# A change to a kernel

A Trainium2 kernel in raw Bass. Each change is traced through the code before it is run; then its result is given, and at the end why.

## The inputs

From the reference program:

~~~python
kernel_name = 'mk_dlrm_tower_d1_rec_r8_2dd2ba'
~~~

The reference program's inputs, by name, type and shape:

~~~text
dense_ctx: float32 [512, 16]
ids: int32 [512, 32]
tbl_0: float32 [1000, 16]
tbl_1: float32 [1250, 16]
tbl_2: float32 [125000, 16]
tbl_3: float32 [1000, 16]
tbl_4: float32 [1000, 16]
tbl_5: float32 [1000, 16]
tbl_6: float32 [1000, 16]
tbl_7: float32 [125000, 16]
tbl_8: float32 [1000, 16]
tbl_9: float32 [12500, 16]
tbl_10: float32 [12500, 16]
tbl_11: float32 [12500, 16]
tbl_12: float32 [1000, 16]
tbl_13: float32 [1000, 16]
tbl_14: float32 [1250, 16]
tbl_15: float32 [125000, 16]
tbl_16: float32 [1250, 16]
tbl_17: float32 [1250, 16]
tbl_18: float32 [1000, 16]
tbl_19: float32 [12500, 16]
tbl_20: float32 [125000, 16]
tbl_21: float32 [12500, 16]
tbl_22: float32 [1250, 16]
tbl_23: float32 [125000, 16]
tbl_24: float32 [125000, 16]
tbl_25: float32 [125000, 16]
tbl_26: float32 [1000, 16]
tbl_27: float32 [1000, 16]
tbl_28: float32 [1250, 16]
tbl_29: float32 [1000, 16]
tbl_30: float32 [1000, 16]
tbl_31: float32 [1250, 16]
W_top1: float32 [208, 512]
b_top1: float32 [512]
W_top2: float32 [512, 256]
b_top2: float32 [256]
W_top3: float32 [256, 1]
L0_rec_W0: float32 [32, 32, 64]
L0_rec_W1: float32 [32, 64, 64]
L0_rec_W2: float32 [32, 64, 64]
~~~

## The kernel

This version passes the check below.

~~~python
from contextlib import ExitStack
import concourse.bass as bass
from concourse import mybir
B, M, D, K = 512, 32, 16, 64
P = 128
NCH = B // P
GRP = 512
PAIR = 2 * GRP
COLS = P * D
NT0 = M // 2 // 4 + 1
NT = M * K // P
TG = 4
NG = NT // TG
H1, H2 = 512, 256
RING_V = 4
RING_G = 2
RING_A = 2
PHASES = [(1, 0), (1, 1), (2, 0), (2, 1)]
POOL_TILES = {(1, 0): (7, 13), (1, 1): (3, 7, 11, 14), (2, 0): (3, 7, 11, 14), (2, 1): (5, 11)}
POOL_TILES_LAST = {(1, 0): (2, 5, 8, 11, 14), (1, 1): (2, 5, 8, 11, 14), (2, 0): (2, 5, 8, 11, 14),
                   (2, 1): (3, 6, 9, 12, 14)}
GATHERS = {(2, 1): (5, 7), (1, 0): (7, 6), (1, 1): (4, 3, 0, 0), (2, 0): (0, 0, 0, 0)}
L0_PAIR0 = [((2, 1), t) for t in (0, 2, 4, 6, 8, 10)]
L0_PAIR1 = [((1, 0), t) for t in (0, 2, 4, 6, 8, 10)]
SPLIT1, SPLIT2 = ((1, 1), 11), ((1, 1), 14)
TURN, SPREAD0, SPREAD1 = ((2, 0), 3), ((2, 0), 9), ((2, 0), 11)
SUMS = {((1, 0), 5): (0, 0), ((1, 1), 3): (0, 1), ((1, 1), 7): (1, 0), ((2, 0), 6): (1, 1),
        ((2, 1), 6): (2, 0)}
SUM_BEFORE = ((1, 0), 3)
class Counts:
    def __init__(self, pool_tiles):
        self.pool_tiles = pool_tiles
        self.vector, self.pool = {}, {}
        v = g = 0
        for ph in PHASES:
            for t in range(NT):
                self.vector[ph, t], self.pool[ph, t] = v, g
                if self.by_pool(ph, t):
                    g += 1
                else:
                    v += 1
        self.vector_total, self.pool_total = v, g
    def by_pool(self, ph, t):
        return t in self.pool_tiles[ph]
    def vector_after(self, ph, t):
        return self.vector[ph, t] + (not self.by_pool(ph, t))
    def pool_after(self, ph, t):
        return self.pool[ph, t] + self.by_pool(ph, t)
BODY, END = Counts(POOL_TILES), Counts(POOL_TILES_LAST)
VN, GN = BODY.vector_total, BODY.pool_total
AN = 2 * NT0
assert VN % RING_V == 0 and GN % RING_G == 0 and AN % RING_A == 0
assert sum(map(sum, GATHERS.values())) == M
def cin_tower(nc, ids, tables, spread, w0, w0_t, w0_diag, w0_mh, w0_hm, w1, w2, w_top1, b_top1,
              w_top2, b_top2, w_top3, dense_t, out):
    f32, bf16, i32 = mybir.dt.float32, mybir.dt.bfloat16, mybir.dt.int32
    ALU, ACT, AX = mybir.AluOpType, mybir.ActivationFunctionType, mybir.AxisListType
    ctx = ExitStack()
    with ctx:
        def sb(name, shape, dt=f32):
            return ctx.enter_context(nc.sbuf_tensor(name, shape, dt))
        def ps(name, shape, dt=f32):
            return ctx.enter_context(nc.psum_tensor(name, shape, dt))
        def sem(name):
            return ctx.enter_context(nc.semaphore(name))
        x0_dram = nc.dram_tensor("x0_dram", (NCH, 2, M, PAIR), f32, kind="Internal").ap()
        x0b = sb("x0b", [P, 2, NT, PAIR])
        w1_sb = sb("w1_sb", [P, NT, K])
        w2_sb = sb("w2_sb", [P, NT, K])
        w0_sb = sb("w0_sb", [P, NT0, K])
        spread_sb = sb("spread_sb", [P, NT0 + 1, P], bf16)
        ids_all = sb("ids_all", [P, NCH, M], i32)
        ids_sb = sb("ids_sb", [P, M], i32)
        rows = sb("rows", [P, M, D])
        parts = sb("parts", [P, D, 4, M], bf16)
        parts_t = sb("parts_t", [P, COLS], bf16)
        x0_rows = sb("x0_rows", [2 * M, PAIR])
        x_pool = sb("x_pool", [P, 2, PAIR])
        z_v = sb("z_v", [P, RING_V, PAIR])
        z_g = sb("z_g", [P, RING_G, PAIR])
        z_a = sb("z_a", [P, RING_A, PAIR])
        act_sb = sb("act_sb", [P, 2, GRP])
        d_sums = sb("d_sums", [P, 3, B])
        d_part = sb("d_part", [P, P])
        b1_sb = sb("b1_sb", [P, H1 // P])
        b2_sb = sb("b2_sb", [P, H2 // P])
        early = x0b[:, 1, :, :].rearrange("p t c -> p (t c)")
        w0_all = early[0:M, 0:M * K]
        w0_all_t = early[0:M, M * K:2 * M * K]
        w0_sum = early[0:M, 2 * M * K:2 * M * K + K]
        w0_twice = early[0:M, 2 * M * K + K:2 * M * K + 2 * K]
        w0_add = early[:, 2 * M * K + 2 * K:2 * M * K + 2 * K + (NT0 - 1) * K].rearrange("p (t k) -> p t k", k=K)
        late = x0b[:, 0, :, :].rearrange("p t c -> p (t c)")
        wt1_z = late[:, 0:3 * H1].rearrange("p (l n) -> p l n", l=3)
        wt1_d = late[0:D, 2048:2048 + H1]
        dense_sb = late[0:D, 2560:2560 + B]
        wt2 = late[:, 3072:4096].rearrange("p (t n) -> p t n", n=H2)
        wt3 = late[:, 4096:4098]
        h1 = late[:, 5120:5120 + H1 // P * B].rearrange("p (t c) -> p t c", c=B)
        h2 = late[:, 7168:7168 + H2 // P * B].rearrange("p (t c) -> p t c", c=B)
        y_sb = late[0:1, 8192:8192 + B]
        acc = ps("acc", [P, 2, GRP])
        x_ps = ps("x_ps", [P, 2, PAIR])
        q_ps = ps("q_ps", [P, PAIR])
        turned = q_ps[:, :].bitcast(bf16)
        ids_in, ids_ready = sem("ids_in"), sem("ids_ready")
        consts_in, w0_in, w1_in, w2_in, top_in = (sem(n) for n in ("consts_in", "w0_in", "w1_in", "w2_in", "top_in"))
        zero_done, w0_step, w0_ready = sem("zero_done"), sem("w0_step"), sem("w0_ready")
        gathered = sem("gathered")
        part0_done, rest1_done, part1_done = sem("part0_done"), sem("rest1_done"), sem("part1_done")
        split_done = sem("split_done")
        turn_done, parts_t_done = sem("turn_done"), sem("parts_t_done")
        spread_done, x0_rows_done = sem("spread_done"), sem("x0_rows_done")
        x0_stored = [sem(f"x0_stored_{p}") for p in range(2)]
        x0b_in = [[sem(f"x0b_in_{p}_{g}") for g in range(NG)] for p in range(2)]
        q_ready = sem("q_ready")
        z_v_made, z_g_made, z_a_made = sem("z_v_made"), sem("z_g_made"), sem("z_a_made")
        z_v_free, z_g_free, z_a_free = sem("z_v_free"), sem("z_g_free"), sem("z_a_free")
        x_ps_done = [sem(f"x_ps_done_{p}") for p in range(2)]
        x_pool_done = [sem(f"x_pool_done_{p}") for p in range(2)]
        acts_out = [sem(f"acts_out_{p}") for p in range(2)]
        acts_free = [sem(f"acts_free_{p}") for p in range(2)]
        d_part_done = sem("d_part_done")
        mlp_mm, mlp_act, y_done, y_out = sem("mlp_mm"), sem("mlp_act"), sem("y_done"), sem("y_out")
        sp_step, pool_step = sem("sp_step"), sem("pool_step")
        def q_buffer(pair, j):
            return q_ps[:, :] if (pair * NT0 + j) % 2 == 0 else x_ps[:, pair, :]
        def steps_at(hooks, ph, t):
            for at, step in hooks:
                if at == (ph, t):
                    step()
        block = ctx.enter_context(nc.Block())
        @block.sync
        def _(sp):
            def x0_round_trip(c, first):
                for p in range(2):
                    sp.wait_ge(x0_rows_done, 2 * c + p + 1)
                    sp.sem_inc(sp_step, 1)
                    sp.dma_start(x0_dram[c, p], x0_rows[M * p:M * p + M, :]).then_inc(x0_stored[p], 16)
                for p in range(2):
                    sp.wait_ge(x0_stored[p], 16 * (c + 1))
                    sp.sem_inc(sp_step, 1)
                    if first and p == 1:
                        sp.wait_ge(w0_ready, 1)
                    for g in range(NG):
                        if not first:
                            t = TG * g + TG - 1
                            sp.wait_ge(z_v_made, (c - 1) * VN + BODY.vector_after((2, p), t))
                            sp.sem_inc(sp_step, 1)
                            sp.wait_ge(z_g_made, (c - 1) * GN + BODY.pool_after((2, p), t))
                            sp.sem_inc(sp_step, 1)
                        for t in range(TG * g, TG * (g + 1)):
                            src = x0_dram[c, p, 2 * t:2 * t + 2, :]
                            src = src.rearrange("m (o n) -> m o n", o=1).to_broadcast([2, K, PAIR])
                            sp.dma_start(x0b[:, p, t, :], src).then_inc(x0b_in[p][g], 16)
            sp.dma_start(ids_all[:, :, :], ids.rearrange("(c p) f -> p c f", p=P)).then_inc(ids_in, 16)
            x0_round_trip(0, True)
            with sp.Fori(0, NCH - 1) as c:
                x0_round_trip(c + 1, False)
            sp.wait_ge(z_v_made, (NCH - 1) * VN + END.vector_after((2, 0), NT - 1))
            sp.wait_ge(z_g_made, (NCH - 1) * GN + END.pool_after((2, 0), NT - 1))
            z_rows = w_top1[0:3 * K, :].rearrange("(l k) n -> k l n", k=K)
            sp.dma_start(wt1_z[0:K, :, :], z_rows).then_inc(top_in, 16)
            sp.dma_start(wt1_z[K:P, :, :], z_rows).then_inc(top_in, 16)
            sp.dma_start(wt1_d, w_top1[3 * K:3 * K + D, :]).then_inc(top_in, 16)
            sp.dma_start(dense_sb, dense_t).then_inc(top_in, 16)
            sp.dma_start(wt2, w_top2.rearrange("(t p) n -> p t n", p=P)).then_inc(top_in, 16)
            sp.dma_start(wt3, w_top3).then_inc(top_in, 16)
            sp.wait_ge(y_done, 1)
            sp.dma_start(out.rearrange("b o -> o b"), y_sb).then_inc(y_out, 16)
            sp.wait_ge(y_out, 16)
        @block.gpsimd
        def _(pool):
            def start_gathers(c):
                if isinstance(c, int) and c == 0:
                    pool.wait_ge(ids_in, 16)
                    pool.tensor_copy(ids_sb[:, :], ids_all[:, 0, :]).then_inc(ids_ready, 1)
                    pool.wait_ge(ids_ready, 1)
                    return
                pool.wait_ge(gathered, 16 * M * c)
                pool.tensor_copy(ids_sb[:, :], ids_all[:, bass.ds(c, 1), :].rearrange("p c f -> p (c f)"))\
                    .then_inc(ids_ready, 1)
                pool.wait_ge(ids_ready, c + 1)
                pool.sem_inc(pool_step, 1)
                pool.wait_ge(split_done, c)
                pool.sem_inc(pool_step, 1)
            def gather(f):
                pool.indirect_dma_start(rows[:, f, :], None, tables[f],
                                        bass.IndirectOffsetOnAxis(ids_sb[:, f:f + 1], 0)).then_inc(gathered, 16)
            def phase(ph, c, count, field):
                layer, p = ph
                for n, t in enumerate(count.pool_tiles[ph]):
                    if field is not None:
                        for _ in range(GATHERS[ph][n]):
                            gather(field)
                            field += 1
                    if n == 0:
                        pool.wait_ge(x_pool_done[p], 2 * c + layer)
                    pool.wait_ge(x0b_in[p][t // TG], 16 * TG * (c + 1))
                    k = count.pool[ph, t]
                    pool.wait_ge(z_g_free, c * GN + k + 1)
                    pool.tensor_tensor(z_g[:, k % RING_G, :], x_pool[:, p, :], x0b[:, p, t, :],
                                       ALU.mult).then_inc(z_g_made, 1)
                return field
            def from_layer1(c, count, field):
                for ph in PHASES[:3]:
                    field = phase(ph, c, count, field)
            start_gathers(0)
            for f in range(M):
                gather(f)
            start_gathers(1)
            early_fields = sum(GATHERS[2, 1])
            for f in range(early_fields):
                gather(f)
            from_layer1(0, BODY, early_fields)
            with pool.Fori(1, NCH - 1) as c:
                start_gathers(c + 1)
                field = phase((2, 1), c - 1, BODY, 0)
                from_layer1(c, BODY, field)
            phase((2, 1), NCH - 2, BODY, None)
            from_layer1(NCH - 1, END, None)
            phase((2, 1), NCH - 1, END, None)
        @block.scalar
        def _(act):
            act.dma_start(spread_sb[:, :, :], spread.rearrange("t k p -> k t p")).then_inc(consts_in, 16)
            act.dma_start(w0_sb[:, 0:NT0 - 1, :], w0_mh.rearrange("(t p) k -> p t k", p=P)).then_inc(w0_in, 16)
            act.dma_start(w0_add, w0_hm.rearrange("(t p) k -> p t k", p=P)).then_inc(w0_in, 16)
            act.dma_start(w0_all, w0.rearrange("m h k -> m (h k)")).then_inc(w0_in, 16)
            act.dma_start(w0_all_t, w0_t.rearrange("m h k -> m (h k)")).then_inc(w0_in, 16)
            act.dma_start(w0_twice, w0_diag).then_inc(w0_in, 16)
            act.dma_start(w1_sb[:, :, :], w1.rearrange("(t p) k -> p t k", p=P)).then_inc(w1_in, 16)
            act.dma_start(w2_sb[:, :, :], w2.rearrange("(t p) k -> p t k", p=P)).then_inc(w2_in, 16)
            act.dma_start(b1_sb[:, :], b_top1).then_inc(consts_in, 16)
            act.dma_start(b2_sb[:, :], b_top2).then_inc(consts_in, 16)
            def part0(c):
                act.wait_ge(gathered, 16 * M * (c + 1))
                act.activation(parts[:, :, 0, :].rearrange("p d m -> p m d"), rows[:, :, :],
                               ACT.Copy).then_inc(part0_done, 1)
            def part1(c):
                act.wait_ge(rest1_done, c + 1)
                act.activation(parts[:, :, 1, :].rearrange("p d m -> p m d"), rows[:, :, :],
                               ACT.Copy).then_inc(part1_done, 1)
            def turn(c):
                act.wait_ge(turn_done, c + 1)
                act.activation(parts_t[:, :], turned, ACT.Copy).then_inc(parts_t_done, 1)
            def spread_half(c, p):
                act.wait_ge(spread_done, 2 * c + p + 1)
                act.activation(x0_rows[M * p:M * p + M, :], q_ps[0:M, :], ACT.Copy).then_inc(x0_rows_done, 1)
            def squares(c, p):
                for t in range(NT0):
                    n = p * NT0 + t
                    act.wait_ge(q_ready, c * AN + n + 1)
                    act.wait_ge(z_a_free, c * AN + n + 1)
                    act.activation(z_a[:, n % RING_A, :], q_buffer(p, t), ACT.Square).then_inc(z_a_made, 1)
            def evict(layer, p, c, base=None, count=None):
                if layer == 0:
                    act.wait_ge(z_a_free, RING_A + c * AN + (p + 1) * NT0)
                else:
                    act.wait_ge(z_v_free, RING_V + c * VN + count.vector_after((layer, p), NT - 1))
                if layer < 2:
                    for dst, done in ((x_ps, x_ps_done[p]), (x_pool, x_pool_done[p])):
                        for grp in range(2):
                            for half in range(2):
                                last = act.activation(
                                    dst[half * K:(half + 1) * K, p, grp * GRP:(grp + 1) * GRP],
                                    acc[grp * K:(grp + 1) * K, p, :], ACT.Relu)
                        last.then_inc(done, 1)
                act.wait_ge(acts_free[p], 3 * c + layer + 1)
                act.activation(act_sb[:, p, :], acc[:, p, :], ACT.Relu).then_inc(acts_out[p], 1)
            act.sem_inc(acts_out[1], 1)
            part0(0)
            part1(0)
            turn(0)
            spread_half(0, 0)
            spread_half(0, 1)
            squares(0, 0)
            evict(0, 0, 0)
            def chunk(c, count, last):
                squares(c, 1)
                evict(0, 1, c)
                evict(1, 0, c, count=count)
                if not last:
                    part0(c + 1)
                    part1(c + 1)
                evict(1, 1, c, count=count)
                if not last:
                    turn(c + 1)
                    spread_half(c + 1, 0)
                    spread_half(c + 1, 1)
                evict(2, 0, c, count=count)
                if not last:
                    squares(c + 1, 0)
                    evict(0, 0, c + 1)
                evict(2, 1, c, count=count)
            with act.Fori(0, NCH - 1) as c:
                chunk(c, BODY, False)
            chunk(NCH - 1, END, True)
            act.wait_ge(consts_in, 48)
            for n in range(H1 // P):
                act.wait_ge(mlp_mm, n + 1)
                act.activation(h1[:, n, :], x_ps[:, n // 2, (n % 2) * GRP:(n % 2 + 1) * GRP], ACT.Relu,
                               bias=b1_sb[:, n:n + 1]).then_inc(mlp_act, 1)
            for n in range(H2 // P):
                act.wait_ge(mlp_mm, H1 // P + n + 1)
                act.activation(h2[:, n, :], q_ps[:, n * GRP:(n + 1) * GRP], ACT.Relu,
                               bias=b2_sb[:, n:n + 1]).then_inc(mlp_act, 1)
            act.wait_ge(mlp_mm, (H1 + H2) // P + 1)
            act.activation(y_sb, acc[0:1, 0, :], ACT.Copy).then_inc(y_done, 1)
        @block.vector
        def _(dve):
            dve.memset(parts[:, :, 3, :], 0.0).then_inc(zero_done, 1)
            dve.memset(w0_sb[:, NT0 - 1, :], 0.0).then_inc(zero_done, 1)
            for p in range(2):
                dve.sem_inc(acts_free[p], 1)
            dve.wait_ge(w0_in, 80)
            w0_pairs = w0_sb[:, 0:NT0 - 1, :]
            dve.tensor_tensor(w0_pairs, w0_pairs, w0_add, ALU.add).then_inc(w0_step, 1)
            dve.tensor_tensor(w0_all, w0_all, w0_all_t, ALU.add).then_inc(w0_step, 1)
            dve.wait_ge(w0_step, 2)
            dve.tensor_scalar(w0_pairs, w0_pairs, 0.5, None, ALU.mult).then_inc(w0_step, 1)
            dve.tensor_reduce(w0_sum, w0_all.rearrange("m (h k) -> m k h", k=K), AX.X, ALU.add).then_inc(w0_step, 1)
            dve.tensor_scalar(w0_twice, w0_twice, 2.0, None, ALU.mult).then_inc(w0_step, 1)
            dve.wait_ge(w0_step, 5)
            twice = w0_sb[P - M:P, NT0 - 2, :]
            dve.tensor_scalar(twice, twice, 0.5, None, ALU.mult).then_inc(w0_step, 1)
            dve.wait_ge(zero_done, 2)
            dve.scalar_tensor_tensor(w0_sb[0:M, NT0 - 1, :], w0_sum, -0.5, w0_twice, ALU.mult,
                                     ALU.add).then_inc(w0_step, 1)
            dve.wait_ge(w0_step, 7)
            dve.sem_inc(w0_ready, 1)
            def split1(c):
                dve.wait_ge(part0_done, c + 1)
                dve.tensor_tensor(rows[:, :, :], rows[:, :, :], parts[:, :, 0, :].rearrange("p d m -> p m d"),
                                  ALU.subtract).then_inc(rest1_done, 1)
            def split2(c):
                dve.wait_ge(part1_done, c + 1)
                dve.tensor_tensor(parts[:, :, 2, :].rearrange("p d m -> p m d"), rows[:, :, :],
                                  parts[:, :, 1, :].rearrange("p d m -> p m d"),
                                  ALU.subtract).then_inc(split_done, 1)
            def sums(layer, p, c):
                n = 3 * c + layer
                dve.wait_ge(acts_out[p], n + 1 + p)
                src = act_sb[:, p, :].rearrange("p (d b) -> p b d", b=P)
                dst = d_sums[:, layer, bass.ds(c * P, P)]
                if p == 0:
                    dve.tensor_reduce(dst, src, AX.X, ALU.add).then_inc(acts_free[p], 1)
                    return
                if not (isinstance(n, int) and n == 0):
                    dve.wait_ge(d_part_done, n)
                dve.tensor_reduce(d_part[:, :], src, AX.X, ALU.add).then_inc(acts_free[p], 1)
                dve.wait_ge(acts_free[p], n + 2)
                dve.tensor_tensor(dst, dst, d_part[:, :], ALU.add).then_inc(d_part_done, 1)
            def chunk(c, count, first, last):
                hooks = [(at, lambda lp=lp: sums(*lp, c)) for at, lp in SUMS.items()]
                if not first:
                    hooks.append((SUM_BEFORE, lambda: sums(2, 1, c - 1)))
                if not last:
                    hooks += [(SPLIT1, lambda: split1(c + 1)), (SPLIT2, lambda: split2(c + 1))]
                for ph in PHASES:
                    layer, p = ph
                    for t in range(NT):
                        steps_at(hooks, ph, t)
                        if count.by_pool(ph, t):
                            continue
                        k = count.vector[ph, t]
                        if t == 0:
                            dve.wait_ge(x_ps_done[p], 2 * c + layer)
                        if count.vector[ph, TG * (t // TG)] == k:
                            dve.wait_ge(x0b_in[p][t // TG], 16 * TG * (c + 1))
                        dve.wait_ge(z_v_free, c * VN + k + 1)
                        dve.tensor_tensor(z_v[:, k % RING_V, :], x_ps[:, p, :], x0b[:, p, t, :],
                                          ALU.mult).then_inc(z_v_made, 1)
            split1(0)
            split2(0)
            chunk(0, BODY, True, False)
            with dve.Fori(1, NCH - 1) as c:
                chunk(c, BODY, False, False)
            chunk(NCH - 1, END, False, True)
            sums(2, 1, NCH - 1)
        @block.tensor
        def _(pe):
            pe.wait_ge(consts_in, 48)
            pe.wait_ge(zero_done, 2)
            ident = spread_sb[:, NT0, :]
            pe.sem_inc(z_v_free, RING_V)
            pe.sem_inc(z_g_free, RING_G)
            pe.sem_inc(z_a_free, RING_A)
            def turn_parts(c):
                pe.wait_ge(split_done, c + 1)
                for d in range(D):
                    last = pe.transpose(turned[:, d * P:(d + 1) * P], parts[:, d, :, :].rearrange("p k m -> p (k m)"), ident)
                last.then_inc(turn_done, 1)
            def spread_to(dst, j, p):
                for n in range(2):
                    cols = slice(p * PAIR + n * GRP, p * PAIR + (n + 1) * GRP)
                    last = pe.matmul(dst[:, n * GRP:(n + 1) * GRP], spread_sb[:, j, :], parts_t[:, cols],
                                     start=True, stop=True)
                return last
            def spread_x0(c, p):
                if p == 0:
                    pe.wait_ge(parts_t_done, c + 1)
                else:
                    pe.wait_ge(x0_rows_done, 2 * c + 1)
                spread_to(q_ps[:, :], NT0 - 1, p).then_inc(spread_done, 1)
            def multiply(w, z, p, start, stop):
                for grp in range(2):
                    last = pe.matmul(acc[grp * K:(grp + 1) * K, p, :], w, z[:, grp * GRP:(grp + 1) * GRP],
                                     start=start, stop=stop)
                return last
            def layer0_steps(c, p):
                def first():
                    if p == 0:
                        pe.wait_ge(x0_rows_done, 2 * (c + 1))
                    else:
                        pe.wait_ge(z_a_made, c * AN + NT0)
                    for j in range(2):
                        spread_to(q_buffer(p, j), j, p).then_inc(q_ready, 1)
                    pe.wait_ge(acts_out[p], 3 * c + 1 if p else 3 * c)
                def tile(t):
                    n = p * NT0 + t
                    pe.wait_ge(z_a_made, c * AN + n + 1)
                    if t + 2 < NT0:
                        spread_to(q_buffer(p, t + 2), t + 2, p).then_inc(q_ready, 1)
                    multiply(w0_sb[:, t, :], z_a[:, n % RING_A, :], p, t == 0, t == NT0 - 1).then_inc(z_a_free, 1)
                return [first] + [lambda t=t: tile(t) for t in range(NT0)]
            def chunk(c, count, last):
                hooks = list(zip(L0_PAIR1, layer0_steps(c, 1)))
                if not last:
                    hooks += [(TURN, lambda: turn_parts(c + 1)), (SPREAD0, lambda: spread_x0(c + 1, 0)),
                              (SPREAD1, lambda: spread_x0(c + 1, 1))]
                    hooks += zip(L0_PAIR0, layer0_steps(c + 1, 0))
                for ph in PHASES:
                    layer, p = ph
                    w = (w1_sb, w2_sb)[layer - 1]
                    for t in range(NT):
                        steps_at(hooks, ph, t)
                        if t == 0:
                            pe.wait_ge(acts_out[p], 3 * c + layer + p)
                        if count.by_pool(ph, t):
                            k = count.pool[ph, t]
                            pe.wait_ge(z_g_made, c * GN + k + 1)
                            z, used = z_g[:, k % RING_G, :], z_g_free
                        else:
                            k = count.vector[ph, t]
                            pe.wait_ge(z_v_made, c * VN + k + 1)
                            z, used = z_v[:, k % RING_V, :], z_v_free
                        multiply(w[:, t, :], z, p, t == 0, t == NT - 1).then_inc(used, 1)
            turn_parts(0)
            spread_x0(0, 0)
            spread_x0(0, 1)
            pe.wait_ge(w0_ready, 1)
            pe.wait_ge(x0_rows_done, 2)
            for j in range(2):
                spread_to(q_buffer(0, j), j, 0).then_inc(q_ready, 1)
            for step in layer0_steps(0, 0)[1:]:
                step()
            pe.wait_ge(w1_in, 16)
            pe.wait_ge(w2_in, 16)
            with pe.Fori(0, NCH - 1) as c:
                chunk(c, BODY, False)
            chunk(NCH - 1, END, True)
            pe.wait_ge(acts_out[0], 3 * NCH)
            pe.wait_ge(d_part_done, 3 * NCH)
            pe.wait_ge(top_in, 96)
            for n in range(H1 // P):
                dst = x_ps[:, n // 2, (n % 2) * GRP:(n % 2 + 1) * GRP]
                for l in range(3):
                    pe.matmul(dst, wt1_z[:, l, n * P:(n + 1) * P], d_sums[:, l, :], start=(l == 0), stop=False)
                pe.matmul(dst, wt1_d[:, n * P:(n + 1) * P], dense_sb, start=False, stop=True).then_inc(mlp_mm, 1)
            for n in range(H2 // P):
                for t in range(H1 // P):
                    pe.wait_ge(mlp_act, t + 1)
                    last = pe.matmul(q_ps[:, n * GRP:(n + 1) * GRP], wt2[:, t, n * P:(n + 1) * P], h1[:, t, :],
                                     start=(t == 0), stop=(t == H1 // P - 1))
                last.then_inc(mlp_mm, 1)
            for t in range(H2 // P):
                pe.wait_ge(mlp_act, H1 // P + t + 1)
                last = pe.matmul(acc[0:1, 0, :], wt3[:, t:t + 1], h2[:, t, :], start=(t == 0), stop=(t == H2 // P - 1))
            last.then_inc(mlp_mm, 1)
def kernel(**inputs):
    import ml_dtypes
    import numpy as np
    import concourse.bacc as bacc
    from concourse.bass_utils import run_bass_kernel_spmd
    nc = bacc.Bacc("TRN2", target_bir_lowering=False, num_devices=1)
    arrays = {}
    def give(name, a):
        a = np.ascontiguousarray(a)
        arrays[name] = a
        return nc.dram_tensor(name, a.shape, mybir.dt.from_np(a.dtype), kind="ExternalInput").ap()
    row = np.arange(M * M // 2)
    m, h = row % M, (row % M + row // M + 1) % M
    part_field = np.arange(P)[:, None] % M
    spread = [(part_field == m[i:i + P]) + 1 * (part_field == h[i:i + P]) for i in range(0, len(row), P)]
    spread += [part_field == np.arange(P) % M, np.eye(P)]
    spread = np.stack(spread).astype(ml_dtypes.bfloat16)
    w0 = np.asarray(inputs["L0_rec_W0"])
    args = [
        give("ids", np.asarray(inputs["ids"])),
        [give(f"tbl_{f}", np.asarray(inputs[f"tbl_{f}"])) for f in range(M)],
        give("spread", spread),
        give("w0", w0),
        give("w0_t", w0.transpose(1, 0, 2)),
        give("w0_diag", w0[np.arange(M), np.arange(M)]),
        give("w0_mh", w0[m, h]),
        give("w0_hm", w0[h, m]),
        give("w1", np.asarray(inputs["L0_rec_W1"]).reshape(M * K, K)),
        give("w2", np.asarray(inputs["L0_rec_W2"]).reshape(M * K, K)),
        give("w_top1", np.asarray(inputs["W_top1"])),
        give("b_top1", np.asarray(inputs["b_top1"]).reshape(-1, P).T),
        give("w_top2", np.asarray(inputs["W_top2"])),
        give("b_top2", np.asarray(inputs["b_top2"]).reshape(-1, P).T),
        give("w_top3", np.asarray(inputs["W_top3"]).reshape(-1, P).T),
        give("dense_t", np.asarray(inputs["dense_ctx"]).T),
        nc.dram_tensor("y", (B, 1), mybir.dt.float32, kind="ExternalOutput").ap(),
    ]
    cin_tower(nc, *args)
    got = run_bass_kernel_spmd(nc, [arrays], core_ids=[0])
    return got.results[0]["y"]
~~~

## The check

Each version is built for the chip and then run in the instruction-level simulator with its race detector on. The run must end, and the outputs must be finite and agree with the reference within bounds. A version can fail by a data race, a semaphore race, a deadlock, NaN or inf, wrong values, a read of memory that it has not written, or a refusal by the build. The simulator fills memory that was never written with NaN and refuses most reads of bytes that still belong to an earlier tile.

## Change 1, to the kernel above

~~~diff
--- before.py
+++ after.py
@@ -8,6 +8,7 @@
 PAIR = 2 * GRP
 COLS = P * D
 NT0 = M // 2 // 4 + 1
+NQ = NT0 - 1
 NT = M * K // P
 TG = 4
 NG = NT // TG
@@ -20,6 +21,7 @@
 POOL_TILES_LAST = {(1, 0): (2, 5, 8, 11, 14), (1, 1): (2, 5, 8, 11, 14), (2, 0): (2, 5, 8, 11, 14),
                    (2, 1): (3, 6, 9, 12, 14)}
 GATHERS = {(2, 1): (5, 7), (1, 0): (7, 6), (1, 1): (4, 3, 0, 0), (2, 0): (0, 0, 0, 0)}
+EARLY = 24
 L0_PAIR0 = [((2, 1), t) for t in (0, 2, 4, 6, 8, 10)]
 L0_PAIR1 = [((1, 0), t) for t in (0, 2, 4, 6, 8, 10)]
 SPLIT1, SPLIT2 = ((1, 1), 11), ((1, 1), 14)
@@ -79,9 +81,10 @@
         z_v = sb("z_v", [P, RING_V, PAIR])
         z_g = sb("z_g", [P, RING_G, PAIR])
         z_a = sb("z_a", [P, RING_A, PAIR])
-        act_sb = sb("act_sb", [P, 2, GRP])
-        d_sums = sb("d_sums", [P, 3, B])
+        x3 = sb("x3", [P, PAIR])
+        features = sb("features", [P, 2, B])
         d_part = sb("d_part", [P, P])
+        wt1_b = sb("wt1_b", [P, H1])
         b1_sb = sb("b1_sb", [P, H1 // P])
         b2_sb = sb("b2_sb", [P, H2 // P])
         early = x0b[:, 1, :, :].rearrange("p t c -> p (t c)")
@@ -91,9 +94,7 @@
         w0_twice = early[0:M, 2 * M * K + K:2 * M * K + 2 * K]
         w0_add = early[:, 2 * M * K + 2 * K:2 * M * K + 2 * K + (NT0 - 1) * K].rearrange("p (t k) -> p t k", k=K)
         late = x0b[:, 0, :, :].rearrange("p t c -> p (t c)")
-        wt1_z = late[:, 0:3 * H1].rearrange("p (l n) -> p l n", l=3)
-        wt1_d = late[0:D, 2048:2048 + H1]
-        dense_sb = late[0:D, 2560:2560 + B]
+        wt1_a = late[:, 0:H1]
         wt2 = late[:, 3072:4096].rearrange("p (t n) -> p t n", n=H2)
         wt3 = late[:, 4096:4098]
         h1 = late[:, 5120:5120 + H1 // P * B].rearrange("p (t c) -> p t c", c=B)
@@ -117,14 +118,17 @@
         z_v_made, z_g_made, z_a_made = sem("z_v_made"), sem("z_g_made"), sem("z_a_made")
         z_v_free, z_g_free, z_a_free = sem("z_v_free"), sem("z_g_free"), sem("z_a_free")
         x_ps_done = [sem(f"x_ps_done_{p}") for p in range(2)]
-        x_pool_done = [sem(f"x_pool_done_{p}") for p in range(2)]
         acts_out = [sem(f"acts_out_{p}") for p in range(2)]
         acts_free = [sem(f"acts_free_{p}") for p in range(2)]
+        gathered_early = sem("gathered_early")
+        top_b_in, part2_early = sem("top_b_in"), sem("part2_early")
         d_part_done = sem("d_part_done")
         mlp_mm, mlp_act, y_done, y_out = sem("mlp_mm"), sem("mlp_act"), sem("y_done"), sem("y_out")
         sp_step, pool_step = sem("sp_step"), sem("pool_step")
         def q_buffer(pair, j):
-            return q_ps[:, :] if (pair * NT0 + j) % 2 == 0 else x_ps[:, pair, :]
+            return q_ps[:, :] if (pair * NQ + j) % 2 == 0 else x_ps[:, pair, :]
+        def all_gathered(c):
+            return 16 * M * (c + 1) - 16 * EARLY
         def steps_at(hooks, ph, t):
             for at, step in hooks:
                 if at == (ph, t):
@@ -133,11 +137,16 @@
         @block.sync
         def _(sp):
             def x0_round_trip(c, first):
-                for p in range(2):
+                def store(p):
                     sp.wait_ge(x0_rows_done, 2 * c + p + 1)
                     sp.sem_inc(sp_step, 1)
                     sp.dma_start(x0_dram[c, p], x0_rows[M * p:M * p + M, :]).then_inc(x0_stored[p], 16)
+                store(0)
+                if not first:
+                    store(1)
                 for p in range(2):
+                    if first and p == 1:
+                        store(1)
                     sp.wait_ge(x0_stored[p], 16 * (c + 1))
                     sp.sem_inc(sp_step, 1)
                     if first and p == 1:
@@ -159,11 +168,7 @@
                 x0_round_trip(c + 1, False)
             sp.wait_ge(z_v_made, (NCH - 1) * VN + END.vector_after((2, 0), NT - 1))
             sp.wait_ge(z_g_made, (NCH - 1) * GN + END.pool_after((2, 0), NT - 1))
-            z_rows = w_top1[0:3 * K, :].rearrange("(l k) n -> k l n", k=K)
-            sp.dma_start(wt1_z[0:K, :, :], z_rows).then_inc(top_in, 16)
-            sp.dma_start(wt1_z[K:P, :, :], z_rows).then_inc(top_in, 16)
-            sp.dma_start(wt1_d, w_top1[3 * K:3 * K + D, :]).then_inc(top_in, 16)
-            sp.dma_start(dense_sb, dense_t).then_inc(top_in, 16)
+            sp.dma_start(wt1_a, w_top1[0:P, :]).then_inc(top_in, 16)
             sp.dma_start(wt2, w_top2.rearrange("(t p) n -> p t n", p=P)).then_inc(top_in, 16)
             sp.dma_start(wt3, w_top3).then_inc(top_in, 16)
             sp.wait_ge(y_done, 1)
@@ -177,16 +182,16 @@
                     pool.tensor_copy(ids_sb[:, :], ids_all[:, 0, :]).then_inc(ids_ready, 1)
                     pool.wait_ge(ids_ready, 1)
                     return
-                pool.wait_ge(gathered, 16 * M * c)
+                pool.wait_ge(gathered, all_gathered(c - 1))
                 pool.tensor_copy(ids_sb[:, :], ids_all[:, bass.ds(c, 1), :].rearrange("p c f -> p (c f)"))\
                     .then_inc(ids_ready, 1)
                 pool.wait_ge(ids_ready, c + 1)
                 pool.sem_inc(pool_step, 1)
                 pool.wait_ge(split_done, c)
                 pool.sem_inc(pool_step, 1)
-            def gather(f):
+            def gather(f, done=gathered):
                 pool.indirect_dma_start(rows[:, f, :], None, tables[f],
-                                        bass.IndirectOffsetOnAxis(ids_sb[:, f:f + 1], 0)).then_inc(gathered, 16)
+                                        bass.IndirectOffsetOnAxis(ids_sb[:, f:f + 1], 0)).then_inc(done, 16)
             def phase(ph, c, count, field):
                 layer, p = ph
                 for n, t in enumerate(count.pool_tiles[ph]):
@@ -195,7 +200,7 @@
                             gather(field)
                             field += 1
                     if n == 0:
-                        pool.wait_ge(x_pool_done[p], 2 * c + layer)
+                        pool.wait_ge(acts_out[p], 3 * c + layer + p)
                     pool.wait_ge(x0b_in[p][t // TG], 16 * TG * (c + 1))
                     k = count.pool[ph, t]
                     pool.wait_ge(z_g_free, c * GN + k + 1)
@@ -207,7 +212,7 @@
                     field = phase(ph, c, count, field)
             start_gathers(0)
             for f in range(M):
-                gather(f)
+                gather(f, gathered_early if f < EARLY else gathered)
             start_gathers(1)
             early_fields = sum(GATHERS[2, 1])
             for f in range(early_fields):
@@ -230,68 +235,89 @@
             act.dma_start(w0_twice, w0_diag).then_inc(w0_in, 16)
             act.dma_start(w1_sb[:, :, :], w1.rearrange("(t p) k -> p t k", p=P)).then_inc(w1_in, 16)
             act.dma_start(w2_sb[:, :, :], w2.rearrange("(t p) k -> p t k", p=P)).then_inc(w2_in, 16)
+            act.wait_ge(zero_done, 4)
+            act.dma_start(wt1_b[0:K + D, :], w_top1[P:3 * K + D, :]).then_inc(top_b_in, 16)
+            act.dma_start(features[K:K + D, 1, :], dense_t).then_inc(top_b_in, 16)
             act.dma_start(b1_sb[:, :], b_top1).then_inc(consts_in, 16)
             act.dma_start(b2_sb[:, :], b_top2).then_inc(consts_in, 16)
-            def part0(c):
-                act.wait_ge(gathered, 16 * M * (c + 1))
-                act.activation(parts[:, :, 0, :].rearrange("p d m -> p m d"), rows[:, :, :],
+            def part0(lo=0, hi=M):
+                act.activation(parts[:, :, 0, lo:hi].rearrange("p d m -> p m d"), rows[:, lo:hi, :],
                                ACT.Copy).then_inc(part0_done, 1)
-            def part1(c):
-                act.wait_ge(rest1_done, c + 1)
-                act.activation(parts[:, :, 1, :].rearrange("p d m -> p m d"), rows[:, :, :],
+            def part1(lo=0, hi=M):
+                act.activation(parts[:, :, 1, lo:hi].rearrange("p d m -> p m d"), rows[:, lo:hi, :],
                                ACT.Copy).then_inc(part1_done, 1)
-            def turn(c):
-                act.wait_ge(turn_done, c + 1)
-                act.activation(parts_t[:, :], turned, ACT.Copy).then_inc(parts_t_done, 1)
-            def spread_half(c, p):
+            def turn(c, p):
+                act.wait_ge(turn_done, 2 * c + p + 1)
+                act.activation(parts_t[:, p * PAIR:(p + 1) * PAIR], turned[:, p * PAIR:(p + 1) * PAIR],
+                               ACT.Copy).then_inc(parts_t_done, 1)
+            def save_x0(c, p, src):
                 act.wait_ge(spread_done, 2 * c + p + 1)
-                act.activation(x0_rows[M * p:M * p + M, :], q_ps[0:M, :], ACT.Copy).then_inc(x0_rows_done, 1)
+                act.activation(x0_rows[M * p:M * p + M, :], src[0:M, :], ACT.Copy).then_inc(x0_rows_done, 1)
             def squares(c, p):
                 for t in range(NT0):
                     n = p * NT0 + t
-                    act.wait_ge(q_ready, c * AN + n + 1)
                     act.wait_ge(z_a_free, c * AN + n + 1)
-                    act.activation(z_a[:, n % RING_A, :], q_buffer(p, t), ACT.Square).then_inc(z_a_made, 1)
-            def evict(layer, p, c, base=None, count=None):
+                    if t < NQ:
+                        act.wait_ge(q_ready, (c * 2 + p) * NQ + t + 1)
+                        act.activation(z_a[:, n % RING_A, :], q_buffer(p, t), ACT.Square).then_inc(z_a_made, 1)
+                    else:
+                        act.wait_ge(x0_rows_done, 2 * c + p + 1)
+                        act.activation(z_a[0:M, n % RING_A, :], x0_rows[M * p:M * p + M, :],
+                                       ACT.Square).then_inc(z_a_made, 1)
+            def evict(layer, p, c, count=None):
                 if layer == 0:
                     act.wait_ge(z_a_free, RING_A + c * AN + (p + 1) * NT0)
                 else:
                     act.wait_ge(z_v_free, RING_V + c * VN + count.vector_after((layer, p), NT - 1))
+                def relu(dst, half):
+                    for grp in range(2):
+                        last = act.activation(dst[half * K:(half + 1) * K, grp * GRP:(grp + 1) * GRP],
+                                              acc[grp * K:(grp + 1) * K, p, :], ACT.Relu)
+                    return last
                 if layer < 2:
-                    for dst, done in ((x_ps, x_ps_done[p]), (x_pool, x_pool_done[p])):
-                        for grp in range(2):
-                            for half in range(2):
-                                last = act.activation(
-                                    dst[half * K:(half + 1) * K, p, grp * GRP:(grp + 1) * GRP],
-                                    acc[grp * K:(grp + 1) * K, p, :], ACT.Relu)
-                        last.then_inc(done, 1)
+                    relu(x_ps[:, p, :], 0)
+                    relu(x_ps[:, p, :], 1).then_inc(x_ps_done[p], 1)
                 act.wait_ge(acts_free[p], 3 * c + layer + 1)
-                act.activation(act_sb[:, p, :], acc[:, p, :], ACT.Relu).then_inc(acts_out[p], 1)
+                if layer < 2:
+                    relu(x_pool[:, p, :], 0)
+                    relu(x_pool[:, p, :], 1).then_inc(acts_out[p], 1)
+                else:
+                    relu(x3, p).then_inc(acts_out[p], 1)
             act.sem_inc(acts_out[1], 1)
-            part0(0)
-            part1(0)
-            turn(0)
-            spread_half(0, 0)
-            spread_half(0, 1)
+            act.wait_ge(gathered_early, 16 * EARLY)
+            part0(0, EARLY)
+            act.wait_ge(rest1_done, 1)
+            part1(0, EARLY)
+            act.wait_ge(gathered, all_gathered(0))
+            part0(EARLY, M)
+            act.wait_ge(rest1_done, 2)
+            part1(EARLY, M)
+            turn(0, 0)
+            turn(0, 1)
+            save_x0(0, 0, x_ps[:, 1, :])
             squares(0, 0)
+            save_x0(0, 1, x_ps[:, 1, :])
             evict(0, 0, 0)
             def chunk(c, count, last):
                 squares(c, 1)
                 evict(0, 1, c)
-                evict(1, 0, c, count=count)
+                evict(1, 0, c, count)
                 if not last:
-                    part0(c + 1)
-                    part1(c + 1)
-                evict(1, 1, c, count=count)
+                    act.wait_ge(gathered, all_gathered(c + 1))
+                    part0()
+                    act.wait_ge(rest1_done, c + 3)
+                    part1()
+                evict(1, 1, c, count)
                 if not last:
-                    turn(c + 1)
-                    spread_half(c + 1, 0)
-                    spread_half(c + 1, 1)
-                evict(2, 0, c, count=count)
+                    turn(c + 1, 0)
+                    turn(c + 1, 1)
+                    save_x0(c + 1, 0, q_ps)
+                    save_x0(c + 1, 1, q_ps)
+                evict(2, 0, c, count)
                 if not last:
                     squares(c + 1, 0)
                     evict(0, 0, c + 1)
-                evict(2, 1, c, count=count)
+                evict(2, 1, c, count)
             with act.Fori(0, NCH - 1) as c:
                 chunk(c, BODY, False)
             chunk(NCH - 1, END, True)
@@ -309,7 +335,9 @@
         @block.vector
         def _(dve):
             dve.memset(parts[:, :, 3, :], 0.0).then_inc(zero_done, 1)
-            dve.memset(w0_sb[:, NT0 - 1, :], 0.0).then_inc(zero_done, 1)
+            dve.memset(w0_sb[:, NQ, :], 0.0).then_inc(zero_done, 1)
+            dve.memset(wt1_b[K:P, :], 0.0).then_inc(zero_done, 1)
+            dve.memset(features[K:P, 1, :], 0.0).then_inc(zero_done, 1)
             for p in range(2):
                 dve.sem_inc(acts_free[p], 1)
             dve.wait_ge(w0_in, 80)
@@ -328,34 +356,36 @@
                                      ALU.add).then_inc(w0_step, 1)
             dve.wait_ge(w0_step, 7)
             dve.sem_inc(w0_ready, 1)
-            def split1(c):
-                dve.wait_ge(part0_done, c + 1)
-                dve.tensor_tensor(rows[:, :, :], rows[:, :, :], parts[:, :, 0, :].rearrange("p d m -> p m d"),
+            def split1(n, lo=0, hi=M):
+                dve.wait_ge(part0_done, n)
+                dve.tensor_tensor(rows[:, lo:hi, :], rows[:, lo:hi, :],
+                                  parts[:, :, 0, lo:hi].rearrange("p d m -> p m d"),
                                   ALU.subtract).then_inc(rest1_done, 1)
-            def split2(c):
-                dve.wait_ge(part1_done, c + 1)
-                dve.tensor_tensor(parts[:, :, 2, :].rearrange("p d m -> p m d"), rows[:, :, :],
-                                  parts[:, :, 1, :].rearrange("p d m -> p m d"),
-                                  ALU.subtract).then_inc(split_done, 1)
+            def split2(n, lo=0, hi=M):
+                dve.wait_ge(part1_done, n)
+                return dve.tensor_tensor(parts[:, :, 2, lo:hi].rearrange("p d m -> p m d"), rows[:, lo:hi, :],
+                                         parts[:, :, 1, lo:hi].rearrange("p d m -> p m d"), ALU.subtract)
             def sums(layer, p, c):
                 n = 3 * c + layer
                 dve.wait_ge(acts_out[p], n + 1 + p)
-                src = act_sb[:, p, :].rearrange("p (d b) -> p b d", b=P)
-                dst = d_sums[:, layer, bass.ds(c * P, P)]
+                half = slice(K, P) if layer == 1 else slice(0, K)
+                src = x3[p * K:(p + 1) * K, :] if layer == 2 else x_pool[half, p, :]
+                src = src.rearrange("p (d b) -> p b d", b=P)
+                dst = features[half, layer // 2, bass.ds(c * P, P)]
                 if p == 0:
                     dve.tensor_reduce(dst, src, AX.X, ALU.add).then_inc(acts_free[p], 1)
                     return
                 if not (isinstance(n, int) and n == 0):
                     dve.wait_ge(d_part_done, n)
-                dve.tensor_reduce(d_part[:, :], src, AX.X, ALU.add).then_inc(acts_free[p], 1)
+                dve.tensor_reduce(d_part[half, :], src, AX.X, ALU.add).then_inc(acts_free[p], 1)
                 dve.wait_ge(acts_free[p], n + 2)
-                dve.tensor_tensor(dst, dst, d_part[:, :], ALU.add).then_inc(d_part_done, 1)
+                dve.tensor_tensor(dst, dst, d_part[half, :], ALU.add).then_inc(d_part_done, 1)
             def chunk(c, count, first, last):
                 hooks = [(at, lambda lp=lp: sums(*lp, c)) for at, lp in SUMS.items()]
                 if not first:
                     hooks.append((SUM_BEFORE, lambda: sums(2, 1, c - 1)))
                 if not last:
-                    hooks += [(SPLIT1, lambda: split1(c + 1)), (SPLIT2, lambda: split2(c + 1))]
+                    hooks += [(SPLIT1, lambda: split1(c + 3)), (SPLIT2, lambda: split2(c + 3).then_inc(split_done, 1))]
                 for ph in PHASES:
                     layer, p = ph
                     for t in range(NT):
@@ -370,8 +400,10 @@
                         dve.wait_ge(z_v_free, c * VN + k + 1)
                         dve.tensor_tensor(z_v[:, k % RING_V, :], x_ps[:, p, :], x0b[:, p, t, :],
                                           ALU.mult).then_inc(z_v_made, 1)
-            split1(0)
-            split2(0)
+            split1(1, 0, EARLY)
+            split2(1, 0, EARLY).then_inc(part2_early, 1)
+            split1(2, EARLY, M)
+            split2(2, EARLY, M).then_inc(split_done, 1)
             chunk(0, BODY, True, False)
             with dve.Fori(1, NCH - 1) as c:
                 chunk(c, BODY, False, False)
@@ -387,9 +419,11 @@
             pe.sem_inc(z_a_free, RING_A)
             def turn_parts(c):
                 pe.wait_ge(split_done, c + 1)
-                for d in range(D):
-                    last = pe.transpose(turned[:, d * P:(d + 1) * P], parts[:, d, :, :].rearrange("p k m -> p (k m)"), ident)
-                last.then_inc(turn_done, 1)
+                for p in range(2):
+                    for d in range(p * D // 2, (p + 1) * D // 2):
+                        last = pe.transpose(turned[:, d * P:(d + 1) * P],
+                                            parts[:, d, :, :].rearrange("p k m -> p (k m)"), ident)
+                    last.then_inc(turn_done, 1)
             def spread_to(dst, j, p):
                 for n in range(2):
                     cols = slice(p * PAIR + n * GRP, p * PAIR + (n + 1) * GRP)
@@ -398,10 +432,10 @@
                 return last
             def spread_x0(c, p):
                 if p == 0:
-                    pe.wait_ge(parts_t_done, c + 1)
+                    pe.wait_ge(parts_t_done, 2 * c + 2)
                 else:
                     pe.wait_ge(x0_rows_done, 2 * c + 1)
-                spread_to(q_ps[:, :], NT0 - 1, p).then_inc(spread_done, 1)
+                spread_to(q_ps[:, :], NQ, p).then_inc(spread_done, 1)
             def multiply(w, z, p, start, stop):
                 for grp in range(2):
                     last = pe.matmul(acc[grp * K:(grp + 1) * K, p, :], w, z[:, grp * GRP:(grp + 1) * GRP],
@@ -419,7 +453,7 @@
                 def tile(t):
                     n = p * NT0 + t
                     pe.wait_ge(z_a_made, c * AN + n + 1)
-                    if t + 2 < NT0:
+                    if t + 2 < NQ:
                         spread_to(q_buffer(p, t + 2), t + 2, p).then_inc(q_ready, 1)
                     multiply(w0_sb[:, t, :], z_a[:, n % RING_A, :], p, t == 0, t == NT0 - 1).then_inc(z_a_free, 1)
                 return [first] + [lambda t=t: tile(t) for t in range(NT0)]
@@ -446,12 +480,14 @@
                             z, used = z_v[:, k % RING_V, :], z_v_free
                         multiply(w[:, t, :], z, p, t == 0, t == NT - 1).then_inc(used, 1)
             turn_parts(0)
-            spread_x0(0, 0)
-            spread_x0(0, 1)
-            pe.wait_ge(w0_ready, 1)
-            pe.wait_ge(x0_rows_done, 2)
+            pe.wait_ge(parts_t_done, 1)
+            spread_to(x_ps[:, 1, :], NQ, 0).then_inc(spread_done, 1)
+            pe.wait_ge(parts_t_done, 2)
             for j in range(2):
                 spread_to(q_buffer(0, j), j, 0).then_inc(q_ready, 1)
+            pe.wait_ge(x0_rows_done, 1)
+            spread_to(x_ps[:, 1, :], NQ, 1).then_inc(spread_done, 1)
+            pe.wait_ge(w0_ready, 1)
             for step in layer0_steps(0, 0)[1:]:
                 step()
             pe.wait_ge(w1_in, 16)
@@ -459,20 +495,25 @@
             with pe.Fori(0, NCH - 1) as c:
                 chunk(c, BODY, False)
             chunk(NCH - 1, END, True)
-            pe.wait_ge(acts_out[0], 3 * NCH)
+            def hidden1(n):
+                return x_ps[:, n // 2, (n % 2) * GRP:(n % 2 + 1) * GRP]
+            pe.wait_ge(top_in, 48)
+            pe.wait_ge(top_b_in, 32)
+            pe.wait_ge(d_part_done, 3 * NCH - 1)
+            for n in range(H1 // P):
+                pe.matmul(hidden1(n), wt1_a[:, n * P:(n + 1) * P], features[:, 0, :], start=True, stop=False)
             pe.wait_ge(d_part_done, 3 * NCH)
-            pe.wait_ge(top_in, 96)
             for n in range(H1 // P):
-                dst = x_ps[:, n // 2, (n % 2) * GRP:(n % 2 + 1) * GRP]
-                for l in range(3):
-                    pe.matmul(dst, wt1_z[:, l, n * P:(n + 1) * P], d_sums[:, l, :], start=(l == 0), stop=False)
-                pe.matmul(dst, wt1_d[:, n * P:(n + 1) * P], dense_sb, start=False, stop=True).then_inc(mlp_mm, 1)
-            for n in range(H2 // P):
-                for t in range(H1 // P):
-                    pe.wait_ge(mlp_act, t + 1)
+                pe.matmul(hidden1(n), wt1_b[:, n * P:(n + 1) * P], features[:, 1, :],
+                          start=False, stop=True).then_inc(mlp_mm, 1)
+            for t in range(H1 // P):
+                pe.wait_ge(mlp_act, t + 1)
+                for n in range(H2 // P):
                     last = pe.matmul(q_ps[:, n * GRP:(n + 1) * GRP], wt2[:, t, n * P:(n + 1) * P], h1[:, t, :],
                                      start=(t == 0), stop=(t == H1 // P - 1))
-                last.then_inc(mlp_mm, 1)
+                    if t == H1 // P - 1:
+                        last.then_inc(mlp_mm, 1)
+            pe.wait_ge(acts_out[0], 3 * NCH)
             for t in range(H2 // P):
                 pe.wait_ge(mlp_act, H1 // P + t + 1)
                 last = pe.matmul(acc[0:1, 0, :], wt3[:, t:t + 1], h2[:, t, :], start=(t == 0), stop=(t == H2 // P - 1))
~~~

### Trace

1. The hunks, in order.
   - `NQ = 4` and `EARLY = 24` are added.
   - SBUF: `act_sb`, `d_sums` go; `x3`, `features`, `wt1_b` come. `wt1_a` replaces the `late` views `wt1_z`, `wt1_d` and `dense_sb`.
   - Semaphores: `x_pool_done` goes; `gathered_early`, `top_b_in`, `part2_early` come. `q_buffer` uses `NQ`.
   - sync: first-chunk store order, fewer top loads.
   - gpsimd: `all_gathered`, split gather semaphore, waits on `acts_out`.
   - scalar: `wt1_b`/dense loads, parts by field range, `turn` by half, `save_x0`, fifth square from `x0_rows`, `evict` reordered.
   - vector: two more memsets, ranged splits, `sums` from `x_pool`/`x3`.
   - tensor: transposes by half, prologue spreads into `x_ps[:, 1, :]`, only `NQ` spreads per pair, top MLP reordered.

2. Space per partition: 4 KiB + 6 KiB leave (`act_sb`, `d_sums`), 4 + 4 + 2 KiB arrive (`x3`, `features`, `wt1_b`). The sum is unchanged.

3. Are the MLP operands fully written? `features[0:64, 0]` is layer 0, `[64:128, 0]` layer 1, `[0:64, 1]` layer 2, `[64:80, 1]` dense, `[80:128, 1]` the memset. `wt1_b[0:80]` takes rows 128 to 207 of `w_top1`, and 80 to 127 are zeros. The scalar loads follow `act.wait_ge(zero_done, 4)`, so the overlap at 64 to 79 is ordered. The vector memsets are the first vector instructions, so that wait cannot cycle. `zero_done >= 2` still means the first two memsets, since they finish in FIFO order.

4. Does the accumulation in `hidden1` survive four open groups? `x_ps[:, n // 2, (n % 2) * GRP:...]` is 2 KiB, one bank per n. The Trainium skill's page PSUM — Partial Sum Buffer confines a first matmul's clear to its bank and quadrants, so the groups do not disturb each other. The two groups in `q_ps` are likewise one bank each.

5. Does `evict` deadlock by waiting `acts_free` before writing `x_pool`? `evict(1,0)` needs `acts_free[0] >= 3c+2`, met by `sums(0,0)` at ((1,0),5). `evict(1,1)` needs `sums(0,1)` at ((1,1),3). `evict(0,1,c)` needs `sums(2,1,c-1)` at ((1,0),3), whose `acts_out[1] >= 3c+1` was met by the preceding `evict(2,1)`. Pool's `acts_out[p] >= 3c+layer+p` equals the value after `evict(layer-1,p)`. No cycle. The earlier Pool reads of `x_pool` are finished because tile 15 is a vector tile in every phase and `z_v_free` for it follows all `z_g` tiles on the tensor queue.

6. Split counters: the prologue makes `part0_done`, `rest1_done`, `part1_done` equal 2, and chunk c then waits c+3: 3 for c=0, 5 for c=2. `split_done` is 1 after the prologue and c+2 later, as `turn_parts(c+1)` expects. Transposes by half: `turned` half p is 1024 bf16, one bank, so the scalar read of half 0 and the tensor write of half 1 are in different banks.

7. The fifth square writes only `z_a[0:M, ...]`, while `multiply` reads all 128 partitions. Slot 0 (n=4) was filled whole by n=2, and slot 1 (n=9) by n=7, so the remainder is finite, and `w0_sb[32:, NQ]` is zero. The product is zero there. This closes.

8. Is `ids_sb` still protected? `start_gathers(1)` waits `gathered >= all_gathered(0) = 512 - 384 = 128`, the last 8 gathers only, then overwrites `ids_sb`. The first 24 increment `gathered_early`, which Pool never waits on. The DMA page says a software-generated DMA posts on all 16 engines and that the increment lands after earlier writes of each engine, so the chip probably orders these; whether the race detector credits this is not shown. A possible finding, not decisive.

9. Prologue spreads on the tensor engine. After `parts_t_done >= 1`, `spread_to(x_ps[:, 1, :], NQ, 0)`; after `parts_t_done >= 2`, j=0 to `q_ps` and j=1 to `x_ps[:, 0, :]`; after `x0_rows_done >= 1`, `spread_to(x_ps[:, 1, :], NQ, 1)` raises `spread_done` to 2. The scalar side runs `save_x0(0, 0, x_ps[:, 1, :])`, `squares(0, 0)`, then `save_x0(0, 1, x_ps[:, 1, :])`. The second spread is guarded from the first save by `x0_rows_done >= 1`.

10. Who next writes `x_ps[:, 1, :]`, and does it wait for the second save? In chunk 0 the hook at ((1,0),0) is `first` of `layer0_steps(0, 1)`. It waits `pe.wait_ge(z_a_made, c * AN + NT0)`, that is 5, then spreads j=0 and j=1 into `q_buffer(1, j)`. For j=1, (1*4+1)%2 = 1, so the destination is `x_ps[:, 1, :]`.

11. The fifth `z_a_made` comes from the last instruction of `squares(0, 0)`. `save_x0(0, 1, ...)` is issued after it, so `z_a_made = 5` says nothing about that save.
    The old `pe.wait_ge(x0_rows_done, 2)` in the prologue is deleted, leaving only `x0_rows_done >= 1`. The other tensor waits before the hook are `w0_ready`, `z_a_made` 1 to 5, `w1_in`, `w2_in`; none follows the save. The hook runs before the `acts_out[0]` wait of tile 0, because `steps_at` precedes `if t == 0`. `acts_out[1] >= 1` comes after the spreads and is met by the initial increment.

12. So the scalar read of `x_ps[0:32, 1, :]` and the tensor write of `x_ps[:, 1, :]` are unordered. Both touch the same two banks in quadrant 0. The engines are independent queues, and the PSUM page names such an overlap a collision raised by hardware. The remaining multiply of tile 4 and the j=0 spread only delay the write; they order nothing. Later chunks are safe: there `save_x0` reads `q_ps`, and `first` for p=0 waits `x0_rows_done >= 2(c+1)`.

13. Weighing: the unordered pair on `x_ps[:, 1, :]` in the first chunk is present on every schedule as a missing edge, and a race detector that goes by ordering should report it. The `ids_sb` overwrite is a weaker second candidate of the same class, and may be met earlier. Counts, layout and deadlock checks closed. The forecast is a data race.

Verdict before the run: it fails with a data race (chance of passing: 8 in 100).

### Result

The version failed with a data race.

~~~text
PsumBankConflict: PSUM bank conflict (core 0): PE WRITE(x_ps) and the earlier Activation READ(x_ps) both use PSUM bank 4, partitions 0-31, and nothing orders them: the earlier instruction is Activation instruction #25 and engine PE is only synchronized with Activation instructions through #24.
Prior Instruction I-917 : ACT Activation wait:S[spread_done]>=2 out=[dt.float32@x0_rows_set+32768:[[1024, 32], [1, 1024]]] in=[dt.float32@x_ps_set+1024:[[2048, 32], [1, 1024]], 0, 1, 0] func=ActivationFunctionType.Copy  update:S[x0_rows_done]++1
Current Instruction I-1876 :  PE Matmult out=[dt.float32@x_ps_set+1024:[[2048, 128], [1, 512]]] in=[dt.bfloat16@parts_t_set+1024:[[2048, 128], [1, 512]], dt.bfloat16@spread_sb_set+128:[[768, 128], [1, 128]]] start_tensor_calc=True stop_tensor_calc=True tile_size=(128, 128) tile_position=(0, 0) 
~~~

## Trying a fix

Steps 10 to 12 found it: I-917, Activation #25, is `save_x0(0, 1, ...)`, and I-1876 is the j=1 spread into `x_ps[:, 1, :]`. PE knows Activation through #24. A wait must cover #25, after the prologue steps, since the fifth square needs their `z_a_free`.

~~~diff
--- before.py
+++ after.py
@@ -491,4 +491,5 @@
             for step in layer0_steps(0, 0)[1:]:
                 step()
+            pe.wait_ge(x0_rows_done, 2)
             pe.wait_ge(w1_in, 16)
             pe.wait_ge(w2_in, 16)
~~~

Count 2 of `x0_rows_done` is raised by the second save, so every later spread into `x_ps[:, 1, :]` follows its read. The save needs only `spread_done` at 2 and the squares before it, all fed by tensor work already issued, so no cycle forms. The next increment follows later spreads. Space is unchanged. A later fault in the evictions or the top layers could still have been hidden, but their counts close. Chance of passing: 87 in 100.

The patched version passed the check.

The run confirms that the added wait ends the reported conflict and that no second fault shows under this check; the patched version was not run on a chip. It cures the fault: the wait counts the save's own increment. The price is an order that the fault did not require: the j=0 spread of pair 1 into `q_ps`, which did not need the save, now waits for it too. The wait did not have to follow all five prologue tiles, as the try says: the fifth square waits for `z_a_free` at 5, which the initial 2 and the first three tiles give.

## Why change 1 failed

The rule comes from the message and the Trainium skill's page PSUM — Partial Sum Buffer: two engines on one bank and quadrant need an ordering edge. Before the change both saves read `q_ps`, and the prologue waited for both of them before its layer-0 spreads. On the chip a colliding read mostly returns wrong data, and a write that lands first replaces x0 values not yet saved.

The trace in hindsight. The forecast was right, by the right cause; steps 10 to 12 decided it.

Step 8 left open whether overwriting `ids_sb` after a wait on only the last 8 gathers is reported. That code stands unchanged in the patched version, which passed, so the check accepts it. Ring order alone orders nothing across engines, but here the waited count of `gathered` has increments on all 16. The pass alone settles nothing about the chip, and the step's ordering there was a probability, not a proof.

To carry over. When a PSUM read-out is moved to another buffer or later in its engine's queue, check that the next access by another engine to its bank and quadrant waits, directly or through other waits, on the read-out's own increment or on one ordered after it. An increment from an instruction issued before the read-out does not cover it.
